# A change to a kernel

A Trainium2 kernel in raw Bass. Each change is traced through the code before it is run; then its result is given, and at the end why.

## The inputs

From the reference program:

~~~python
kernel_name = 'mk_conv_preact_d1_conv_nchw384_9683d1'
_drawn_inputs = setup_inputs
def setup_inputs(seed: int = 0):
    np.random.seed(seed)
    _w = jnp.asarray
    def _rec_inputs():
        import jax
        import jax.numpy as jnp
        _gk = jax.random.key(seed)
        x = -0.0002221 + 1 * jax.random.normal(jax.random.fold_in(_gk, 1), (16, 384, 64, 64), jnp.float32)
        return x
    x = _rec_inputs()
    def _L0_conv_setup():
        import jax, jax.numpy as jnp
        import numpy as np
        DIM = 384
        HEAD_DIM = 32
        NUM_HEADS = DIM // HEAD_DIM
        DOWN = 2
        EPS = 1e-12
        def conv1x1(x, w, b):
            y = jnp.einsum('oc,bchw->bohw', w, x)
            if b is not None:
                y = y + b[None, :, None, None]
            return y
        key = jax.random.key(seed)
        ks = jax.random.split(key, 7)
        s = 1.0 / np.sqrt(DIM)
        x = jax.random.normal(ks[0], (16, DIM, 64, 64), dtype=jnp.float32)
        qk_w = jax.random.normal(ks[1], (2 * DIM, DIM), dtype=jnp.float32) * s
        qk_b = jax.random.normal(ks[2], (2 * DIM,), dtype=jnp.float32) * 0.02
        v_w = jax.random.normal(ks[3], (DIM, DIM), dtype=jnp.float32) * s
        v_b = jax.random.normal(ks[4], (DIM,), dtype=jnp.float32) * 0.02
        proj_w = jax.random.normal(ks[5], (DIM, DIM), dtype=jnp.float32) * s
        proj_b = jax.random.normal(ks[6], (DIM,), dtype=jnp.float32) * 0.02
        temperature = jnp.ones((NUM_HEADS, 1, 1), dtype=jnp.float32)
        return {'x': x, 'qk_w': qk_w, 'qk_b': qk_b, 'v_w': v_w, 'v_b': v_b, 'proj_w': proj_w, 'proj_b': proj_b, 'temperature': temperature}
    _L0_conv_all = _L0_conv_setup()
    _L0_conv_in = {k: v for k, v in _L0_conv_all.items() if k in ('qk_w', 'qk_b', 'v_w', 'v_b', 'proj_w', 'proj_b', 'temperature', )}
    del _L0_conv_all
    return {
        "x": x,
        "L0_conv_qk_w": _L0_conv_in["qk_w"],
        "L0_conv_qk_b": _L0_conv_in["qk_b"],
        "L0_conv_v_w": _L0_conv_in["v_w"],
        "L0_conv_v_b": _L0_conv_in["v_b"],
        "L0_conv_proj_w": _L0_conv_in["proj_w"],
        "L0_conv_proj_b": _L0_conv_in["proj_b"],
        "L0_conv_temperature": _L0_conv_in["temperature"],
    }
def setup_inputs(seed=0):
    import zlib
    import numpy as np
    out = dict(_drawn_inputs(seed))
    spreads = {'L0_conv_temperature': (1.0, 0.6)}
    factors = {'L0_conv_qk_w': 36.521, 'L0_conv_qk_b': 64.0, 'L0_conv_v_b': 22.959}
    for name, (base, spread) in spreads.items():
        noise = np.random.default_rng([zlib.crc32(name.encode()), seed]).standard_normal(out[name].shape)
        drawn = base * np.exp(spread * noise) if base else spread * noise
        out[name] = jnp.asarray(drawn.astype(out[name].dtype))
    for name, factor in factors.items():
        out[name] = (out[name] * factor).astype(out[name].dtype)
    return out
~~~

## The kernel

This version passes the check below. Parts that the changes do not touch are left out, as marked.

~~~python
from contextlib import ExitStack
import concourse.bass as bass
from concourse import mybir
F32 = mybir.dt.float32
F32R = mybir.dt.float32r
I32 = mybir.dt.int32
ALU = mybir.AluOpType
ACT = mybir.ActivationFunctionType
AX = mybir.AxisListType
P = 128
HEAD = 32
POOL = 2
GROUPS = 32
GN_EPS = 1e-5
NORM_EPS = 1e-12
MASKED = -1e30
RSQRT_MAGIC = float(0x5F3759DF)
def conv_attention_program(nc, x, qk_w, qk_b, v_w, v_b, proj_w, proj_b, temperature, out):
    B, C, H, W = x.shape
    NT = C // P
    HW = H * W
    CH = 512
    NCH = HW // CH
    NPOS = HW // (POOL * POOL)
    PCH = NPOS // NCH
    UNITS = NCH * NT
    GP = (C // GROUPS) // NT
    XSLOTS = 2 * NCH
    CG = C + 2
    KQ = 2 * P
    assert PCH == P and NT == 3 and C % GROUPS == 0 and B % 2 == 0 and NCH == 8
    xv = x.rearrange("b (p t) h w -> b p t (h w)", t=NT)
    ov = out.rearrange("b (p t) h w -> b p t (h w)", t=NT)
    TAKE_AT = {7: 0, 8: 1, 9: 2, 10: 3, 12: 4, 15: 5, 18: 6, 21: 7}
    with ExitStack() as ctx:
        def sb(name, shape, dt=F32):
            return ctx.enter_context(nc.sbuf_tensor(name, shape, dt))
        def sem(name):
            return ctx.enter_context(nc.semaphore(name))
        xs = sb("xs", [P, XSLOTS, NT * CH])
# ... lines 41 to 51 left out
        g_hi = sb("g_hi", [P, NT, CG], F32R)
        g_lo = sb("g_lo", [P, NT, CG], F32R)
# ... lines 54 to 60 left out
        ident = sb("ident", [P, P])
        own_head = sb("own_head", [P, P])
        group_avg = sb("group_avg", [P, P])
# ... lines 64 to 83 left out
        mv = cols(2)
        gmv = cols(2)
        dev = cols(1)
        dev2 = cols(1)
        var = cols(1)
        rstd = cols(1)
        negmean = cols(2)
# ... lines 91 to 108 left out
        bp = small2[:, 3:6]
# ... lines 110 to 112 left out
        main_bank = [ctx.enter_context(nc.psum_tensor(f"main{i}", [P, CH], F32)) for i in range(4)]
        bank_a, bank_b, bank_c, bank_d = [
            ctx.enter_context(nc.psum_tensor(f"chain{i}", [P, CH], F32)) for i in range(4)]
# ... lines 116 to 120 left out
        consts_ready = sem("consts_ready")
# ... lines 122 to 138 left out
        dev_ready = sem("dev_ready")
# ... lines 140 to 143 left out
        xT_hi_ready = sem("xT_hi_ready")
        xT_lo_ready = sem("xT_lo_ready")
        gram_done = sem("gram_done")
        g_hi_ready = sem("g_hi_ready")
        g_lo_ready = sem("g_lo_ready")
        g_turned = sem("g_turned")
# ... lines 150 to 165 left out
        p1_lo_ready = sem("p1_lo_ready")
        m_done = sem("m_done")
        m_scaled = sem("m_scaled")
# ... lines 169 to 172 left out
        bias_ready = sem("bias_ready")
        def wait_count(eng, semaphore, value):
            if isinstance(value, int) and value <= 0:
                return
            eng.wait_ge(semaphore, value)
# ... lines 178 to 180 left out
        def fixed(b):
            return Step(b, b % 2, b // 2)
        def following(s, n):
            return Step(s.b + n, (s.parity + n) % 2, s.half + (s.parity + n) // 2)
        def pair(i):
            return Step(2 * i + 1, 1, i), Step(2 * i + 2, 0, i + 1)
        def slot(s, j):
            return NCH * s.parity + j
# ... lines 189 to 192 left out
        SMALL_LOADS = 4 + 2 + 1 + 1 + 1
# ... lines 194 to 208 left out
            def step(s, reloads):
                for j in range(NCH):
                    if j < reloads:
                        reload(s, j)
                    store(s, j)
# ... lines 214 to 233 left out
        def _(pool):
# ... lines 235 to 238 left out
            nc.gpsimd.affine_select(out=ident[:, :], in_=ident[:, :], compare_op=ALU.not_equal, fill=1.0,
                                    base=0, pattern=[[-1, P]], channel_multiplier=1).then_inc(consts_ready, 1)
            for m, width, fill in ((own_head, HEAD, MASKED), (group_avg, GP, 0.0)):
                v = m[:, :].rearrange("p (k w) -> p k w", w=width)
# ... lines 243 to 246 left out
            for m, width, fill in ((own_head, HEAD, MASKED), (group_avg, GP, 0.0)):
                v = m[:, :].rearrange("p (k w) -> p k w", w=width)
                nc.gpsimd.affine_select(out=v, in_=v, compare_op=ALU.is_ge, fill=fill, base=width - 1,
                                        pattern=[[width, P // width], [0, width]],
                                        channel_multiplier=-1).then_inc(consts_ready, 1)
        @block.tensor
        def _(pe):
            def three_passes(dst, lhs, rhs, start, stop, skip=False):
                nc.tensor.matmul(dst, lhs[0], rhs[0], start=start, stop=False, skip_group_check=skip)
                nc.tensor.matmul(dst, lhs[0], rhs[1], start=False, stop=False, skip_group_check=skip)
                return nc.tensor.matmul(dst, lhs[1], rhs[0], start=False, stop=stop, skip_group_check=skip)
            def unit(s, u):
# ... lines 259 to 264 left out
                for t in range(NT):
                    last = three_passes(
                        main_bank[u % 4][:, :],
                        (m_hi[:, s.parity, t, o * P:(o + 1) * P], m_lo[:, s.parity, t, o * P:(o + 1) * P]),
                        (x_hi[:, j % 2, t, :], x_lo[:, j % 2, t, :]), t == 0, t == NT - 1)
                last.then_inc(unit_done, 1)
            def group_mean(s):
                pe.wait_ge(stats_ready, s.b + 1)
                wait_count(pe, m_scaled, NT * s.b)
                wait_count(pe, bias_ready, s.b)
                nc.tensor.matmul(bank_c[:, 0:2], group_avg[:, :], mv, start=True, stop=True)\
                    .then_inc(gmean_done, 1)
            def group_var(s):
                pe.wait_ge(dev_ready, s.b + 1)
                nc.tensor.matmul(bank_d[:, 0:1], group_avg[:, :], dev2, start=True, stop=True)\
                    .then_inc(gvar_done, 1)
            def turn(s, c):
                bank = bank_c if c % 2 == 0 else bank_d
                if c % (NCH // 2) == 0:
                    pe.wait_ge(pooled_ready, 2 * s.b + c // (NCH // 2) + 1)
                if c >= 2:
                    pe.wait_ge(xT_hi_ready, NCH * s.b + c - 1)
                    pe.wait_ge(xT_lo_ready, NCH * s.b + c - 1)
                for t in range(NT):
                    last = nc.tensor.transpose(bank[:, t * P:(t + 1) * P],
                                               pooled[:, t, c * PCH:(c + 1) * PCH], ident[:, :])
                last.then_inc(turned, 1)
            def gram(s, c):
                pe.wait_ge(xT_hi_ready, NCH * s.b + c + 1)
                pe.wait_ge(xT_lo_ready, NCH * s.b + c + 1)
                if c == 0:
                    pe.wait_ge(ones_ready, s.b + 1)
                    pe.wait_ge(zeros_ready, s.b + 1)
                h, l = xT_hi[:, c % 2, :], xT_lo[:, c % 2, :]
                first, final = c == 0, c == NCH - 1
                three_passes(bank_a[:, 0:CG], (h[:, 0:P], l[:, 0:P]), (h[:, 0:CG], l[:, 0:CG]), first, final)
                three_passes(bank_b[:, 0:CG - P], (h[:, P:2 * P], l[:, P:2 * P]),
                             (h[:, P:CG], l[:, P:CG]), first, final, skip=True)
                three_passes(bank_b[:, CG - P:2 * CG - 3 * P], (h[:, 2 * P:3 * P], l[:, 2 * P:3 * P]),
                             (h[:, 2 * P:CG], l[:, 2 * P:CG]), False, final, skip=True)\
                    .then_inc(gram_done, 1)
            def turn_gram(s):
                for ready, g, bank in ((g_hi_ready, g_hi, bank_c), (g_lo_ready, g_lo, bank_d)):
                    pe.wait_ge(ready, s.b + 1)
                    if bank is bank_c:
                        pe.wait_ge(xT_hi_ready, NCH * (s.b + 1))
                        pe.wait_ge(xT_lo_ready, NCH * (s.b + 1))
                    for n, (row, col) in enumerate(((0, 1), (0, 2), (1, 2))):
                        last = nc.tensor.transpose(bank[:, n * P:(n + 1) * P],
                                                   g[:, row, col * P:(col + 1) * P].bitcast(F32), ident[:, :])
                    last.then_inc(g_turned, 1)
            def t_block(s, blk):
                if blk == 0:
                    pe.wait_ge(g_hi_full, s.b + 1)
                    pe.wait_ge(g_lo_full, s.b + 1)
                else:
                    pe.wait_ge(t_hi_ready, NT * s.b + blk)
                    pe.wait_ge(t_lo_ready, NT * s.b + blk)
                for i, dst in enumerate((bank_a[:, 0:KQ], bank_a[:, KQ:2 * KQ], bank_b[:, 0:KQ])):
                    for k in range(NT):
                        last = three_passes(dst, (g_hi[:, k, i * P:(i + 1) * P], g_lo[:, k, i * P:(i + 1) * P]),
                                            (wT_hi[:, k, blk, :], wT_lo[:, k, blk, :]), k == 0, k == NT - 1)
                last.then_inc(t_done, 1)
            def s_block(s, blk):
                pe.wait_ge(t_hi_ready, NT * s.b + blk + 1)
                pe.wait_ge(t_lo_ready, NT * s.b + blk + 1)
                if blk == 0:
                    pe.wait_ge(sums_hi_ready, s.b + 1)
                    pe.wait_ge(sums_lo_ready, s.b + 1)
                if blk == 2:
                    pe.wait_ge(s_read, NT * s.b + 1)
                bank = bank_d if blk == 1 else bank_c
                for w0, dst, c0 in ((0, bank[:, 0:KQ + 2], 0), (P, bank[:, KQ + 2:KQ + 2 + P + 2], P)):
                    for k in range(NT):
                        last = three_passes(dst, (wT_hi[:, k, blk, w0:w0 + P], wT_lo[:, k, blk, w0:w0 + P]),
                                            (t_hi[:, k, c0:KQ + 2], t_lo[:, k, c0:KQ + 2]), k == 0, k == NT - 1)
                last.then_inc(s_done, 1)
            def turn_scores(s):
                pe.wait_ge(s_scaled, s.b + 1)
                for src, bank in ((st, bank_c), (rows, bank_d)):
                    for blk in range(NT):
                        last = nc.tensor.transpose(bank[:, blk * P:(blk + 1) * P], src[:, blk, :], ident[:, :])
                last.then_inc(s_turned, 1)
            def fold_proj(s):
                pe.wait_ge(attn_ready, s.b + 1)
                for blk, bank in enumerate((bank_a, bank_b, bank_d)):
                    nc.tensor.matmul(bank[:, 0:C], attn[:, blk, :], wpT[:, blk, :], start=True, stop=True)\
                        .then_inc(p1_done, 1)
            def fold_value(s):
                pe.wait_ge(p1_hi_ready, NT * (s.b + 1))
                pe.wait_ge(p1_lo_ready, NT * (s.b + 1))
                for t, bank in enumerate((bank_c, bank_a, bank_b)):
                    for blk in range(NT):
                        last = three_passes(bank[:, 0:C], (wv_hi[:, blk, t, :], wv_lo[:, blk, t, :]),
                                            (g_hi[:, blk, 0:C], g_lo[:, blk, 0:C]), blk == 0, blk == NT - 1)
                    last.then_inc(m_done, 1)
                for o in range(NT):
                    for blk in range(NT):
                        for part, g in enumerate((g_hi, g_lo)):
                            last = nc.tensor.matmul(bank_d[:, 2 * o:2 * o + 2], g[:, blk, o * P:(o + 1) * P],
                                                    bv_split[:, blk, :], start=(blk == 0 and part == 0),
                                                    stop=(blk == NT - 1 and part == 1))
                last.then_inc(bias_done, 1)
            def chain(s, u):
                if u == 0:
                    group_mean(s)
                if u == 1:
                    group_var(s)
                if 4 <= u <= 7:
                    gram(s, 2 * (u - 4))
                    gram(s, 2 * (u - 4) + 1)
                if 3 <= u <= 6:
                    turn(s, 2 * (u - 3))
                    turn(s, 2 * (u - 3) + 1)
                if u == 8:
                    turn_gram(s)
                if 10 <= u <= 12:
                    s_block(s, u - 10)
                if 9 <= u <= 11:
                    t_block(s, u - 9)
                if u == 14:
                    turn_scores(s)
                if u == 17:
                    fold_proj(s)
                if u == 19:
                    fold_value(s)
            pe.wait_ge(consts_ready, 3)
            pe.wait_ge(raw_loaded, 16 * 3)
            n = 0
            for blk in range(NT):
                for t in range(NT):
                    bank = main_bank[n % 4]
# ... lines 397 to 399 left out
                    for half, row in ((0, NT + blk), (1, blk)):
                        last = nc.tensor.transpose(bank[:, half * P:(half + 1) * P],
                                                   raw_qk[:, row, :].rearrange("p (c t) -> p t c", t=NT)[:, t, :],
                                                   ident[:, :])
                    last.then_inc(w_transposed, 1)
                    n += 1
            for blk in range(NT):
                bank = (bank_a, bank_b, bank_c)[blk]
                for t in range(NT):
                    last = nc.tensor.transpose(bank[:, t * P:(t + 1) * P],
                                               raw_p[:, t, blk * P:(blk + 1) * P], ident[:, :])
                last.then_inc(w_transposed, 1)
            pe.wait_ge(w_hi_ready, NT * NT + 2 * NT)
            pe.wait_ge(w_lo_ready, NT * NT + NT)
            for u in range(UNITS):
                chain(fixed(0), u)
            def step(s, with_chain=True):
                for u in range(UNITS):
                    if with_chain:
                        chain(following(s, 1), u)
                    unit(s, u)
            step(fixed(0))
            with pe.Fori(0, (B - 2) // 2) as i:
                for s in pair(i):
                    step(s)
            step(fixed(B - 1), with_chain=False)
        @block.scalar
        def _(act):
            def split_hi(s, j):
                act.wait_ge(x_loaded[slot(s, j)], 16 * (s.half + 1))
                if j < 2:
                    act.wait_ge(mean_ready, s.b + 1)
                wait_count(act, unit_done, UNITS * s.b + NT * (j - 1))
                nc.scalar.activation(x_hi[:, j % 2, :, :].rearrange("p t n -> p (t n)"), xs[:, slot(s, j), :],
                                     ACT.Identity, bias=negmean[:, s.parity:s.parity + 1]).then_inc(hi_ready, 1)
            def evacuate(s, u):
                j, o = divmod(u, NT)
                if u == 0:
                    act.wait_ge(bias_ready, s.b + 1)
                if o == 0:
                    wait_count(act, out_stored[j % 2], 16 * ((NCH // 2) * s.b + j // 2))
                act.wait_ge(unit_done, UNITS * s.b + u + 1)
                nc.scalar.activation(staged[:, j % 2, o, :], main_bank[u % 4][:, :], ACT.Identity,
                                     bias=bias[:, NT * s.parity + o:NT * s.parity + o + 1]).then_inc(evacuated, 1)
            def take_squares(s, j):
                act.wait_ge(x_loaded[slot(s, j)], 16 * (s.half + 1))
                if j == 0:
                    act.wait_ge(shift_ready, s.b + 1)
                    wait_count(act, stats_ready, s.b)
                wait_count(act, squares_taken, NCH * s.b + j)
                nc.scalar.activation(squares[:, :], xs[:, slot(s, j), :], ACT.Square, bias=neg_shift,
                                     accum_out=sum_squares[:, j:j + 1]).then_inc(squares_taken, 1)
            def xT_high(s, c):
                act.wait_ge(turned, NCH * s.b + c + 1)
                if c >= 2:
                    act.wait_ge(gram_done, NCH * s.b + c - 1)
                else:
                    wait_count(act, s_done, NT * s.b)
                bank = bank_c if c % 2 == 0 else bank_d
                nc.scalar.activation(xT_hi[:, c % 2, 0:C], bank[:, 0:C], ACT.Copy).then_inc(xT_hi_ready, 1)
            def gram_high(s):
                act.wait_ge(gram_done, NCH * (s.b + 1))
                nc.scalar.activation(g_hi[:, 0, :], bank_a[:, 0:CG], ACT.Copy)
                nc.scalar.activation(g_hi[:, 1, P:CG], bank_b[:, 0:CG - P], ACT.Copy)
                nc.scalar.activation(g_hi[:, 2, 2 * P:CG], bank_b[:, CG - P:2 * CG - 3 * P], ACT.Copy)\
                    .then_inc(g_hi_ready, 1)
            def gram_high_lower(s):
                act.wait_ge(g_turned, 2 * s.b + 1)
                nc.scalar.activation(g_hi[:, 1, 0:P], bank_c[:, 0:P], ACT.Copy)
                nc.scalar.activation(g_hi[:, 2, 0:2 * P], bank_c[:, P:3 * P], ACT.Copy).then_inc(g_hi_full, 1)
                act.wait_ge(g_hi_ready, s.b + 1)
                wait_count(act, s_done, NT * s.b)
                nc.scalar.activation(t_hi[:, :, KQ:KQ + 2], g_hi[:, :, C:CG].bitcast(F32), ACT.Copy)\
                    .then_inc(sums_hi_ready, 1)
            def t_high(s, blk):
                act.wait_ge(t_done, NT * s.b + blk + 1)
                if blk == 0:
                    wait_count(act, s_done, NT * s.b)
                nc.scalar.activation(t_hi[:, 0:2, 0:KQ], bank_a[:, :].rearrange("p (i c) -> p i c", i=2), ACT.Copy)
                nc.scalar.activation(t_hi[:, 2, 0:KQ], bank_b[:, 0:KQ], ACT.Copy).then_inc(t_hi_ready, 1)
            def exps(s):
                act.wait_ge(logits_ready, s.b + 1)
                for blk in range(NT):
                    last = nc.scalar.activation(attn[:, blk, :], logits[:, blk, :], ACT.Exp,
                                                bias=neg_max[:, blk:blk + 1], accum_out=exp_sum[:, blk:blk + 1])
                last.then_inc(exp_done, 1)
            def p1_high(s):
                for blk, bank in enumerate((bank_a, bank_b, bank_d)):
                    act.wait_ge(p1_done, NT * s.b + blk + 1)
                    nc.scalar.activation(g_hi[:, blk, 0:C], bank[:, 0:C], ACT.Copy).then_inc(p1_hi_ready, 1)
            def scale_m(s):
                for t, bank in enumerate((bank_c, bank_a, bank_b)):
                    act.wait_ge(m_done, NT * s.b + t + 1)
                    nc.scalar.activation(m_full[:, t, :], bank[:, 0:C], ACT.Copy, scale=rstd).then_inc(m_scaled, 1)
            def m_high(s):
                for t in range(NT):
                    act.wait_ge(m_full_ready, NT * s.b + t + 1)
                    nc.scalar.activation(m_hi[:, s.parity, t, :], m_full[:, t, :], ACT.Copy).then_inc(m_hi_ready, 1)
            def chain(s, u):
                if 3 <= u <= 6:
                    xT_high(s, 2 * (u - 3))
                    xT_high(s, 2 * (u - 3) + 1)
                if u == 7:
                    gram_high(s)
                if u == 8:
                    gram_high_lower(s)
                if 9 <= u <= 11:
                    t_high(s, u - 9)
                if u == 16:
                    exps(s)
                if u == 17:
                    p1_high(s)
                if u == 19:
                    scale_m(s)
                    m_high(s)
            act.dma_start(raw_qk, qk_w.rearrange("(k p) c -> p k c", p=P)).then_inc(raw_loaded, 16)
            act.dma_start(raw_v, v_w.rearrange("(k p) c -> p k c", p=P)).then_inc(raw_loaded, 16)
            act.dma_start(raw_p, proj_w.rearrange("(p t) d -> p t d", t=NT)).then_inc(raw_loaded, 16)
            with nc.allow_non_contiguous_dma(reason="a few hundred single words, once"):
# ... lines 519 to 525 left out
                act.dma_start(bv, v_b.rearrange("(b p) -> p b", p=P)).then_inc(small_loaded, 16)
                act.dma_start(bp, proj_b.rearrange("(p t) -> p t", t=NT)).then_inc(small_loaded, 16)
                act.dma_start(bq_row[:, :, :].rearrange("p b e -> p (b e)"),
                             qk_b[0:C].rearrange("(a n) -> a n", a=1).to_broadcast([P, C])).then_inc(small_loaded, 16)
# ... lines 530 to 540 left out
                nc.scalar.activation(wv_hi[:, blk, :, :], raw_v[:, blk, :].rearrange("p (c t) -> p t c", t=NT),
                                     ACT.Copy).then_inc(w_hi_ready, 1)
            act.wait_ge(small_loaded, 16 * SMALL_LOADS)
            nc.scalar.activation(bv_split[:, :, 0], bv, ACT.Copy).then_inc(w_hi_ready, 1)
            for u in range(UNITS):
                chain(fixed(0), u)
            split_hi(fixed(0), 0)
            split_hi(fixed(0), 1)
            def step(s, with_chain=True, with_squares=True):
                for u in range(UNITS):
                    if with_chain:
                        chain(following(s, 1), u)
                    evacuate(s, u)
                    j, o = divmod(u, NT)
                    if o == NT - 1:
                        if j + 2 < NCH:
                            split_hi(s, j + 2)
                        elif with_chain:
                            split_hi(following(s, 1), j + 2 - NCH)
                    if with_squares and u in TAKE_AT:
                        take_squares(following(s, 2), TAKE_AT[u])
            for j in range(NCH):
                take_squares(fixed(1), j)
            step(fixed(0))
            with act.Fori(0, (B - 4) // 2) as i:
                for s in pair(i):
                    step(s)
            step(fixed(B - 3))
            step(fixed(B - 2), with_squares=False)
            step(fixed(B - 1), with_chain=False, with_squares=False)
        @block.vector
        def _(dve):
            links = {"base": 0, "count": 0, "setup": 0, "per_image": None}
            def link(ins):
                links["count"] += 1
                ins.then_inc(vec_step, 1)
                dve.wait_ge(vec_step, links["base"] + links["count"])
            def open_links(s):
                links["count"] = 0
                links["base"] = links["setup"] + (0 if links["per_image"] is None else links["per_image"] * s.b)
            def close_links():
                assert links["per_image"] in (None, links["count"])
                links["per_image"] = links["count"]
# ... lines 584 to 593 left out
            def split_lo(s, j):
                dve.wait_ge(hi_ready, NCH * s.b + j + 1)
                nc.vector.scalar_tensor_tensor(
                    out=x_lo[:, j % 2, :, :].rearrange("p t n -> p (t n)"), in0=xs[:, slot(s, j), :],
                    scalar=negmean[:, s.parity:s.parity + 1],
                    in1=x_hi[:, j % 2, :, :].rearrange("p t n -> p (t n)").bitcast(F32),
                    op0=ALU.add, op1=ALU.subtract).then_inc(lo_ready, 1)
            def take_pool(s, j):
                dve.wait_ge(x_loaded[slot(s, j)], 16 * (s.half + 1))
                if j == 0:
                    wait_count(dve, turned, NCH * s.b)
                quads = xs[:, slot(s, j), :].rearrange("p (r a c w) -> p r c a w", a=POOL, w=POOL, c=W // POOL)
                dst = pooled[:, :, j * PCH:(j + 1) * PCH]
                nc.vector.tensor_reduce(dst, quads, AX.XY, ALU.add).then_inc(pool_taken, 1)
                dve.wait_ge(pool_taken, NCH * s.b + j + 1)
                nc.vector.bn_stats(bn[:, j, :], dst).then_inc(bn_taken, 1)
                if j == 0:
                    dve.wait_ge(bn_taken, NCH * s.b + 1)
                    nc.vector.tensor_scalar(neg_shift, bn[:, 0, 1:2], -1.0 / (POOL * POOL), None, ALU.mult)\
                        .then_inc(shift_ready, 1)
            def partition_stats(s):
                n = float(NT * HW)
                dve.wait_ge(bn_taken, NCH * (s.b + 1))
                nc.vector.memset(dev, 0.0)
                link(nc.vector.bn_aggr(pooled_mv, bn[:, :, :].rearrange("p k s -> p (k s)")))
                link(nc.vector.scalar_tensor_tensor(out=off_mean, in0=pooled_mv[:, 0:1], scalar=1.0 / (POOL * POOL),
                                                    in1=neg_shift, op0=ALU.mult, op1=ALU.add))
                dve.wait_ge(squares_taken, NCH * (s.b + 1))
                link(nc.vector.tensor_reduce(all_squares, sum_squares, AX.X, ALU.add))
                link(nc.vector.tensor_tensor(off_mean2, off_mean, off_mean, ALU.mult))
                link(nc.vector.tensor_scalar(mv[:, 0:1], pooled_mv[:, 0:1], 1.0 / (POOL * POOL), None, ALU.mult))
                nc.vector.scalar_tensor_tensor(out=mv[:, 1:2], in0=all_squares, scalar=1.0 / n, in1=off_mean2,
                                               op0=ALU.mult, op1=ALU.subtract).then_inc(stats_ready, 1)
            def group_dev(s):
                dve.wait_ge(gmean_done, s.b + 1)
                dve.wait_ge(stats_ready, s.b + 1)
                link(nc.vector.tensor_copy(gmv, bank_c[:, 0:2]))
                link(nc.vector.tensor_tensor(dev, mv[:, 0:1], gmv[:, 0:1], ALU.subtract))
                nc.vector.tensor_tensor(dev2, dev, dev, ALU.mult).then_inc(dev_ready, 1)
            def group_scale(s):
                dve.wait_ge(gvar_done, s.b + 1)
                link(nc.vector.scalar_tensor_tensor(out=var, in0=bank_d[:, 0:1], scalar=GN_EPS, in1=gmv[:, 1:2],
                                                    op0=ALU.add, op1=ALU.add))
                rsqrt(rstd, var)
                nm = negmean[:, s.parity:s.parity + 1]
                link(nc.vector.tensor_scalar(nm, gmv[:, 0:1], -1.0, None, ALU.mult))
                link(nc.vector.tensor_scalar(pool_scale, rstd, 1.0 / (POOL * POOL), None, ALU.mult))
                nc.vector.tensor_tensor(pool_shift, nm, rstd, ALU.mult).then_inc(mean_ready, 1)
                dve.wait_ge(mean_ready, s.b + 1)
                dve.wait_ge(pool_taken, NCH * (s.b + 1))
                for half in range(2):
                    v = pooled[:, :, half * NPOS // 2:(half + 1) * NPOS // 2]
                    nc.vector.tensor_scalar(v, v, pool_scale, pool_shift, ALU.mult, ALU.add)\
                        .then_inc(pooled_ready, 1)
            def constant_columns(s):
                wait_count(dve, s_done, NT * s.b)
                nc.vector.memset(xT_hi[:, :, C:CG].bitcast(F32), 1.0).then_inc(ones_ready, 1)
                nc.vector.memset(xT_lo[:, :, C:CG].bitcast(F32), 0.0).then_inc(zeros_ready, 1)
            def xT_low(s, c):
                dve.wait_ge(xT_hi_ready, NCH * s.b + c + 1)
                bank = bank_c if c % 2 == 0 else bank_d
                nc.vector.tensor_tensor(xT_lo[:, c % 2, 0:C], bank[:, 0:C], xT_hi[:, c % 2, 0:C].bitcast(F32),
                                        ALU.subtract).then_inc(xT_lo_ready, 1)
            def gram_low(s):
                dve.wait_ge(g_hi_ready, s.b + 1)
                for i, src in ((0, bank_a[:, 0:CG]), (1, bank_b[:, 0:CG - P]), (2, bank_b[:, CG - P:2 * CG - 3 * P])):
                    last = nc.vector.tensor_tensor(g_lo[:, i, i * P:CG], src, g_hi[:, i, i * P:CG].bitcast(F32),
                                                   ALU.subtract)
                last.then_inc(g_lo_ready, 1)
            def gram_low_lower(s):
                dve.wait_ge(g_turned, 2 * s.b + 2)
                nc.vector.tensor_copy(g_lo[:, 1, 0:P], bank_d[:, 0:P])
                nc.vector.tensor_copy(g_lo[:, 2, 0:2 * P], bank_d[:, P:3 * P]).then_inc(g_lo_full, 1)
                dve.wait_ge(g_lo_ready, s.b + 1)
                wait_count(dve, s_done, NT * s.b)
                nc.vector.tensor_copy(t_lo[:, :, KQ:KQ + 2], g_lo[:, :, C:CG]).then_inc(sums_lo_ready, 1)
            def t_low(s, blk):
                dve.wait_ge(t_hi_ready, NT * s.b + blk + 1)
                nc.vector.tensor_tensor(t_lo[:, 0:2, 0:KQ], bank_a[:, :].rearrange("p (i c) -> p i c", i=2),
                                        t_hi[:, 0:2, 0:KQ].bitcast(F32), ALU.subtract)
                nc.vector.tensor_tensor(t_lo[:, 2, 0:KQ], bank_b[:, 0:KQ], t_hi[:, 2, 0:KQ].bitcast(F32),
                                        ALU.subtract).then_inc(t_lo_ready, 1)
            def read_scores(s, blk):
                dve.wait_ge(s_done, NT * s.b + blk + 1)
                if blk == 0:
                    wait_count(dve, m_ready, NT * s.b)
                bank = bank_d if blk == 1 else bank_c
                link(nc.vector.tensor_copy(wsum.rearrange("p (s b) -> p s b", s=2)[:, :, blk],
                                           bank[:, KQ:KQ + P + 3:P + 2]))
                nc.vector.scalar_tensor_tensor(out=st[:, blk, :], in0=bq_row[:, blk, :], scalar=wsum[:, blk:blk + 1],
                                               in1=bank[:, P:2 * P], op0=ALU.mult, op1=ALU.add)
                nc.vector.scalar_tensor_tensor(out=rows[:, blk, :], in0=bank[:, 0:P], scalar=1.0, in1=ident[:, :],
                                               op0=ALU.mult, op1=ALU.mult, accum_out=norm2[:, blk:blk + 1])
                nc.vector.scalar_tensor_tensor(out=logits[:, blk, :], in0=bank[:, KQ + 2:KQ + 2 + P], scalar=1.0,
                                               in1=ident[:, :], op0=ALU.mult, op1=ALU.mult,
                                               accum_out=norm2[:, NT + blk:NT + blk + 1]).then_inc(s_read, 1)
# ... lines 690 to 702 left out
            def make_logits(s):
                dve.wait_ge(s_turned, s.b + 1)
                v = [bank[:, 0:C].rearrange("p (b e) -> p b e", b=NT) for bank in (bank_c, bank_d)]
                link(nc.vector.tensor_tensor(rows, v[1], sum_q.unsqueeze(2).to_broadcast([P, NT, P]), ALU.mult))
                link(nc.vector.tensor_tensor(rows, v[0], rows, ALU.add))
                for blk in range(NT):
                    last = nc.vector.scalar_tensor_tensor(out=logits[:, blk, :], in0=rows[:, blk, :],
                                                          scalar=rq_temp[:, blk:blk + 1], in1=own_head[:, :],
                                                          op0=ALU.mult, op1=ALU.add)
                link(last)
                nc.vector.tensor_reduce(neg_max, logits, AX.X, ALU.max, negate=True).then_inc(logits_ready, 1)
            def normalise_attn(s):
                dve.wait_ge(exp_done, s.b + 1)
                link(nc.vector.reciprocal(exp_sum, exp_sum))
                nc.vector.tensor_tensor(attn, attn, exp_sum.unsqueeze(2).to_broadcast([P, NT, P]), ALU.mult)\
                    .then_inc(attn_ready, 1)
            def p1_low(s):
                for blk, bank in enumerate((bank_a, bank_b, bank_d)):
                    dve.wait_ge(p1_hi_ready, NT * s.b + blk + 1)
                    nc.vector.tensor_tensor(g_lo[:, blk, 0:C], bank[:, 0:C], g_hi[:, blk, 0:C].bitcast(F32),
                                            ALU.subtract).then_inc(p1_lo_ready, 1)
            def add_identity(s):
                for t in range(NT):
                    dve.wait_ge(m_scaled, NT * s.b + t + 1)
                    d = m_full[:, t, t * P:(t + 1) * P]
                    nc.vector.tensor_tensor(d, d, ident[:, :], ALU.add).then_inc(m_full_ready, 1)
            def m_low(s):
                for t in range(NT):
                    dve.wait_ge(m_hi_ready, NT * s.b + t + 1)
                    nc.vector.tensor_tensor(m_lo[:, s.parity, t, :], m_full[:, t, :],
                                            m_hi[:, s.parity, t, :].bitcast(F32), ALU.subtract).then_inc(m_ready, 1)
            def make_bias(s):
                dve.wait_ge(bias_done, s.b + 1)
                link(nc.vector.tensor_reduce(bias_raw, bank_d[:, 0:2 * NT].rearrange("p (o h) -> p o h", h=2),
                                             AX.X, ALU.add))
                nc.vector.scalar_tensor_tensor(out=bias[:, NT * s.parity:NT * (s.parity + 1)], in0=bias_raw,
                                               scalar=gmv[:, 0:1], in1=bp, op0=ALU.add, op1=ALU.add)\
                    .then_inc(bias_ready, 1)
            def chain(s, u):
                if u == 0:
                    open_links(s)
                    partition_stats(s)
                    group_dev(s)
                    constant_columns(s)
                if u == 1:
                    group_scale(s)
                if 3 <= u <= 6:
                    xT_low(s, 2 * (u - 3))
                    xT_low(s, 2 * (u - 3) + 1)
                if u == 7:
                    gram_low(s)
                if u == 8:
                    gram_low_lower(s)
                if 9 <= u <= 11:
                    t_low(s, u - 9)
                if 10 <= u <= 12:
                    read_scores(s, u - 10)
                if u == 12:
                    scale_scores(s)
                if u == 14:
                    make_logits(s)
                if u == 16:
                    normalise_attn(s)
                if u == 17:
                    p1_low(s)
                if u == 19:
                    add_identity(s)
                    m_low(s)
                    make_bias(s)
                    close_links()
            for j in range(NCH):
                take_pool(fixed(0), j)
            dve.wait_ge(small_loaded, 16 * SMALL_LOADS)
            link(nc.vector.tensor_scalar(n_bias, kq_bias_flat, float(NPOS), None, ALU.mult))
            for n in range(NT * NT):
                blk, t = divmod(n, NT)
                dve.wait_ge(w_hi_ready, n + 1)
                nc.vector.tensor_tensor(wT_lo[:, t, blk, :], main_bank[n % 4][:, 0:KQ],
                                        wT_hi[:, t, blk, :].bitcast(F32), ALU.subtract).then_inc(w_lo_ready, 1)
            for blk in range(NT):
                dve.wait_ge(w_hi_ready, NT * NT + NT + blk + 1)
                nc.vector.tensor_tensor(wv_lo[:, blk, :, :], raw_v[:, blk, :].rearrange("p (c t) -> p t c", t=NT),
                                        wv_hi[:, blk, :, :].bitcast(F32), ALU.subtract).then_inc(w_lo_ready, 1)
            dve.wait_ge(w_hi_ready, NT * NT + 2 * NT + 1)
            nc.vector.tensor_tensor(bv_split[:, :, 1], bv, bv_split[:, :, 0].bitcast(F32), ALU.subtract)\
                .then_inc(w_lo_ready, 1)
            links["setup"] = links["count"]
            dve.wait_ge(consts_ready, 3)
            for u in range(UNITS):
                chain(fixed(0), u)
            split_lo(fixed(0), 0)
            split_lo(fixed(0), 1)
            for j in range(NCH):
                take_pool(fixed(1), j)
            def step(s, with_chain=True, with_stats=True):
                for u in range(UNITS):
                    j, o = divmod(u, NT)
                    if with_chain:
                        chain(following(s, 1), u)
                    if o == NT - 1:
                        if j + 2 < NCH:
                            split_lo(s, j + 2)
                        elif with_chain:
                            split_lo(following(s, 1), j + 2 - NCH)
                    if with_stats and u in TAKE_AT:
                        take_pool(following(s, 2), TAKE_AT[u])
# ... lines 809 to 815 left out
_INS = ["x", "L0_conv_qk_w", "L0_conv_qk_b", "L0_conv_v_w", "L0_conv_v_b", "L0_conv_proj_w", "L0_conv_proj_b",
        "L0_conv_temperature"]
def kernel(**inputs):
# ... lines 819 to 824 left out
    for name in _INS:
        a = np.ascontiguousarray(inputs[name])
        arrays[name] = a
        args.append(nc.dram_tensor(name, a.shape, mb.dt.from_np(a.dtype), kind="ExternalInput").ap())
    y = nc.dram_tensor("y", inputs["x"].shape, mb.dt.float32, kind="ExternalOutput").ap()
# ... lines 830 to 833 left out
~~~

## The check

Each version is built for the chip and then run in the instruction-level simulator with its race detector on. The run must end, and the outputs must be finite and agree with the reference within bounds. A version can fail by a data race, a semaphore race, a deadlock, NaN or inf, wrong values, a read of memory that it has not written, or a refusal by the build. The simulator fills memory that was never written with NaN and refuses most reads of bytes that still belong to an earlier tile.

## Change 1, to the kernel above

~~~diff
--- before.py
+++ after.py
@@ -31,7 +31,7 @@
     assert PCH == P and NT == 3 and C % GROUPS == 0 and B % 2 == 0 and NCH == 8
     xv = x.rearrange("b (p t) h w -> b p t (h w)", t=NT)
     ov = out.rearrange("b (p t) h w -> b p t (h w)", t=NT)
-    TAKE_AT = {7: 0, 8: 1, 9: 2, 10: 3, 12: 4, 15: 5, 18: 6, 21: 7}
+    TAKE_AT = {8: 0, 9: 1, 10: 2, 11: 3, 13: 4, 16: 5, 19: 6, 21: 7}
     with ExitStack() as ctx:
         def sb(name, shape, dt=F32):
             return ctx.enter_context(nc.sbuf_tensor(name, shape, dt))
@@ -270,18 +270,20 @@
                 last.then_inc(unit_done, 1)
             def group_mean(s):
                 pe.wait_ge(stats_ready, s.b + 1)
-                wait_count(pe, m_scaled, NT * s.b)
-                wait_count(pe, bias_ready, s.b)
-                nc.tensor.matmul(bank_c[:, 0:2], group_avg[:, :], mv, start=True, stop=True)\
+                wait_count(pe, p1_lo_ready, NT * s.b)
+                nc.tensor.matmul(bank_d[:, 8:10], group_avg[:, :], mv, start=True, stop=True)\
                     .then_inc(gmean_done, 1)
             def group_var(s):
                 pe.wait_ge(dev_ready, s.b + 1)
-                nc.tensor.matmul(bank_d[:, 0:1], group_avg[:, :], dev2, start=True, stop=True)\
+                wait_count(pe, bias_ready, s.b)
+                nc.tensor.matmul(bank_d[:, 10:11], group_avg[:, :], dev2, start=True, stop=True)\
                     .then_inc(gvar_done, 1)
             def turn(s, c):
                 bank = bank_c if c % 2 == 0 else bank_d
                 if c % (NCH // 2) == 0:
                     pe.wait_ge(pooled_ready, 2 * s.b + c // (NCH // 2) + 1)
+                if c == 0:
+                    wait_count(pe, m_scaled, NT * s.b)
                 if c >= 2:
                     pe.wait_ge(xT_hi_ready, NCH * s.b + c - 1)
                     pe.wait_ge(xT_lo_ready, NCH * s.b + c - 1)
@@ -303,16 +305,13 @@
                 three_passes(bank_b[:, CG - P:2 * CG - 3 * P], (h[:, 2 * P:3 * P], l[:, 2 * P:3 * P]),
                              (h[:, 2 * P:CG], l[:, 2 * P:CG]), False, final, skip=True)\
                     .then_inc(gram_done, 1)
-            def turn_gram(s):
-                for ready, g, bank in ((g_hi_ready, g_hi, bank_c), (g_lo_ready, g_lo, bank_d)):
-                    pe.wait_ge(ready, s.b + 1)
-                    if bank is bank_c:
-                        pe.wait_ge(xT_hi_ready, NCH * (s.b + 1))
-                        pe.wait_ge(xT_lo_ready, NCH * (s.b + 1))
-                    for n, (row, col) in enumerate(((0, 1), (0, 2), (1, 2))):
-                        last = nc.tensor.transpose(bank[:, n * P:(n + 1) * P],
-                                                   g[:, row, col * P:(col + 1) * P].bitcast(F32), ident[:, :])
-                    last.then_inc(g_turned, 1)
+            def turn_gram(s, ready, g, bank):
+                pe.wait_ge(ready, s.b + 1)
+                pe.wait_ge(xT_lo_ready, NCH * (s.b + 1))
+                for n, (row, col) in enumerate(((0, 1), (0, 2), (1, 2))):
+                    last = nc.tensor.transpose(bank[:, n * P:(n + 1) * P],
+                                               g[:, row, col * P:(col + 1) * P].bitcast(F32), ident[:, :])
+                last.then_inc(g_turned, 1)
             def t_block(s, blk):
                 if blk == 0:
                     pe.wait_ge(g_hi_full, s.b + 1)
@@ -350,7 +349,7 @@
                 for blk, bank in enumerate((bank_a, bank_b, bank_d)):
                     nc.tensor.matmul(bank[:, 0:C], attn[:, blk, :], wpT[:, blk, :], start=True, stop=True)\
                         .then_inc(p1_done, 1)
-            def fold_value(s):
+            def fold_value(s, with_next):
                 pe.wait_ge(p1_hi_ready, NT * (s.b + 1))
                 pe.wait_ge(p1_lo_ready, NT * (s.b + 1))
                 for t, bank in enumerate((bank_c, bank_a, bank_b)):
@@ -358,6 +357,8 @@
                         last = three_passes(bank[:, 0:C], (wv_hi[:, blk, t, :], wv_lo[:, blk, t, :]),
                                             (g_hi[:, blk, 0:C], g_lo[:, blk, 0:C]), blk == 0, blk == NT - 1)
                     last.then_inc(m_done, 1)
+                if with_next:
+                    pe.wait_ge(dev_ready, s.b + 2)
                 for o in range(NT):
                     for blk in range(NT):
                         for part, g in enumerate((g_hi, g_lo)):
@@ -365,29 +366,32 @@
                                                     bv_split[:, blk, :], start=(blk == 0 and part == 0),
                                                     stop=(blk == NT - 1 and part == 1))
                 last.then_inc(bias_done, 1)
-            def chain(s, u):
-                if u == 0:
-                    group_mean(s)
+            def chain(s, u, with_next=True):
+                if 2 <= u <= 9:
+                    gram(s, u - 2)
                 if u == 1:
-                    group_var(s)
-                if 4 <= u <= 7:
-                    gram(s, 2 * (u - 4))
-                    gram(s, 2 * (u - 4) + 1)
-                if 3 <= u <= 6:
-                    turn(s, 2 * (u - 3))
-                    turn(s, 2 * (u - 3) + 1)
-                if u == 8:
-                    turn_gram(s)
-                if 10 <= u <= 12:
-                    s_block(s, u - 10)
-                if 9 <= u <= 11:
-                    t_block(s, u - 9)
-                if u == 14:
+                    turn(s, 0)
+                    turn(s, 1)
+                if 2 <= u <= 7:
+                    turn(s, u)
+                if u == 10:
+                    turn_gram(s, g_hi_ready, g_hi, bank_c)
+                if u == 11:
+                    turn_gram(s, g_lo_ready, g_lo, bank_d)
+                if 13 <= u <= 15:
+                    s_block(s, u - 13)
+                if 12 <= u <= 14:
+                    t_block(s, u - 12)
+                if u == 17:
                     turn_scores(s)
-                if u == 17:
+                if u == 20:
                     fold_proj(s)
-                if u == 19:
-                    fold_value(s)
+                if u == 22:
+                    if with_next:
+                        group_mean(following(s, 1))
+                    fold_value(s, with_next)
+                if u == 23 and with_next:
+                    group_var(following(s, 1))
             pe.wait_ge(consts_ready, 3)
             pe.wait_ge(raw_loaded, 16 * 3)
             n = 0
@@ -411,17 +415,21 @@
                 last.then_inc(w_transposed, 1)
             pe.wait_ge(w_hi_ready, NT * NT + 2 * NT)
             pe.wait_ge(w_lo_ready, NT * NT + NT)
+            group_mean(fixed(0))
+            group_var(fixed(0))
             for u in range(UNITS):
                 chain(fixed(0), u)
-            def step(s, with_chain=True):
+            def step(s, with_chain=True, with_next=True):
                 for u in range(UNITS):
                     if with_chain:
-                        chain(following(s, 1), u)
+                        chain(following(s, 1), u, with_next)
                     unit(s, u)
             step(fixed(0))
-            with pe.Fori(0, (B - 2) // 2) as i:
+            with pe.Fori(0, (B - 4) // 2) as i:
                 for s in pair(i):
                     step(s)
+            step(fixed(B - 3))
+            step(fixed(B - 2), with_next=False)
             step(fixed(B - 1), with_chain=False)
         @block.scalar
         def _(act):
@@ -496,20 +504,22 @@
                     act.wait_ge(m_full_ready, NT * s.b + t + 1)
                     nc.scalar.activation(m_hi[:, s.parity, t, :], m_full[:, t, :], ACT.Copy).then_inc(m_hi_ready, 1)
             def chain(s, u):
-                if 3 <= u <= 6:
-                    xT_high(s, 2 * (u - 3))
-                    xT_high(s, 2 * (u - 3) + 1)
-                if u == 7:
+                if u == 1:
+                    xT_high(s, 0)
+                    xT_high(s, 1)
+                if 2 <= u <= 7:
+                    xT_high(s, u)
+                if u == 9:
                     gram_high(s)
-                if u == 8:
+                if u == 10:
                     gram_high_lower(s)
-                if 9 <= u <= 11:
-                    t_high(s, u - 9)
-                if u == 16:
+                if 12 <= u <= 14:
+                    t_high(s, u - 12)
+                if u == 18:
                     exps(s)
-                if u == 17:
+                if u == 20:
                     p1_high(s)
-                if u == 19:
+                if u == 22:
                     scale_m(s)
                     m_high(s)
             act.dma_start(raw_qk, qk_w.rearrange("(k p) c -> p k c", p=P)).then_inc(raw_loaded, 16)
@@ -544,6 +554,8 @@
             nc.scalar.activation(bv_split[:, :, 0], bv, ACT.Copy).then_inc(w_hi_ready, 1)
             for u in range(UNITS):
                 chain(fixed(0), u)
+                if 8 <= u < 8 + NCH:
+                    take_squares(fixed(1), u - 8)
             split_hi(fixed(0), 0)
             split_hi(fixed(0), 1)
             def step(s, with_chain=True, with_squares=True):
@@ -559,8 +571,6 @@
                             split_hi(following(s, 1), j + 2 - NCH)
                     if with_squares and u in TAKE_AT:
                         take_squares(following(s, 2), TAKE_AT[u])
-            for j in range(NCH):
-                take_squares(fixed(1), j)
             step(fixed(0))
             with act.Fori(0, (B - 4) // 2) as i:
                 for s in pair(i):
@@ -627,12 +637,12 @@
             def group_dev(s):
                 dve.wait_ge(gmean_done, s.b + 1)
                 dve.wait_ge(stats_ready, s.b + 1)
-                link(nc.vector.tensor_copy(gmv, bank_c[:, 0:2]))
+                link(nc.vector.tensor_copy(gmv, bank_d[:, 8:10]))
                 link(nc.vector.tensor_tensor(dev, mv[:, 0:1], gmv[:, 0:1], ALU.subtract))
                 nc.vector.tensor_tensor(dev2, dev, dev, ALU.mult).then_inc(dev_ready, 1)
             def group_scale(s):
                 dve.wait_ge(gvar_done, s.b + 1)
-                link(nc.vector.scalar_tensor_tensor(out=var, in0=bank_d[:, 0:1], scalar=GN_EPS, in1=gmv[:, 1:2],
+                link(nc.vector.scalar_tensor_tensor(out=var, in0=bank_d[:, 10:11], scalar=GN_EPS, in1=gmv[:, 1:2],
                                                     op0=ALU.add, op1=ALU.add))
                 rsqrt(rstd, var)
                 nm = negmean[:, s.parity:s.parity + 1]
@@ -736,39 +746,43 @@
                 link(nc.vector.tensor_reduce(bias_raw, bank_d[:, 0:2 * NT].rearrange("p (o h) -> p o h", h=2),
                                              AX.X, ALU.add))
                 nc.vector.scalar_tensor_tensor(out=bias[:, NT * s.parity:NT * (s.parity + 1)], in0=bias_raw,
-                                               scalar=gmv[:, 0:1], in1=bp, op0=ALU.add, op1=ALU.add)\
+                                               scalar=negmean[:, s.parity:s.parity + 1], in1=bp,
+                                               op0=ALU.subtract, op1=ALU.add)\
                     .then_inc(bias_ready, 1)
-            def chain(s, u):
+            def chain(s, u, with_next=True):
                 if u == 0:
                     open_links(s)
-                    partition_stats(s)
-                    group_dev(s)
                     constant_columns(s)
                 if u == 1:
-                    group_scale(s)
-                if 3 <= u <= 6:
-                    xT_low(s, 2 * (u - 3))
-                    xT_low(s, 2 * (u - 3) + 1)
-                if u == 7:
+                    xT_low(s, 0)
+                    xT_low(s, 1)
+                if 2 <= u <= 7:
+                    xT_low(s, u)
+                if u == 9:
                     gram_low(s)
-                if u == 8:
+                if u == 11:
                     gram_low_lower(s)
-                if 9 <= u <= 11:
-                    t_low(s, u - 9)
-                if 10 <= u <= 12:
-                    read_scores(s, u - 10)
-                if u == 12:
+                if 12 <= u <= 14:
+                    t_low(s, u - 12)
+                if 13 <= u <= 15:
+                    read_scores(s, u - 13)
+                if u == 15:
                     scale_scores(s)
-                if u == 14:
+                if u == 17:
                     make_logits(s)
-                if u == 16:
+                if u == 19:
                     normalise_attn(s)
-                if u == 17:
+                if u == 20:
                     p1_low(s)
-                if u == 19:
+                if u == 22:
+                    if with_next:
+                        partition_stats(following(s, 1))
+                        group_dev(following(s, 1))
                     add_identity(s)
                     m_low(s)
                     make_bias(s)
+                if u == 23 and with_next:
+                    group_scale(following(s, 1))
                     close_links()
             for j in range(NCH):
                 take_pool(fixed(0), j)
@@ -786,19 +800,22 @@
             dve.wait_ge(w_hi_ready, NT * NT + 2 * NT + 1)
             nc.vector.tensor_tensor(bv_split[:, :, 1], bv, bv_split[:, :, 0].bitcast(F32), ALU.subtract)\
                 .then_inc(w_lo_ready, 1)
+            dve.wait_ge(consts_ready, 3)
+            partition_stats(fixed(0))
+            group_dev(fixed(0))
+            group_scale(fixed(0))
             links["setup"] = links["count"]
-            dve.wait_ge(consts_ready, 3)
             for u in range(UNITS):
                 chain(fixed(0), u)
+                if 8 <= u < 8 + NCH:
+                    take_pool(fixed(1), u - 8)
             split_lo(fixed(0), 0)
             split_lo(fixed(0), 1)
-            for j in range(NCH):
-                take_pool(fixed(1), j)
             def step(s, with_chain=True, with_stats=True):
                 for u in range(UNITS):
                     j, o = divmod(u, NT)
                     if with_chain:
-                        chain(following(s, 1), u)
+                        chain(following(s, 1), u, with_stats)
                     if o == NT - 1:
                         if j + 2 < NCH:
                             split_lo(s, j + 2)
~~~

### Trace

1. The hunks, in order:
 - `TAKE_AT`: takes of image s+2 shift to u=8,9,10,11,13,16,19,21.
 - `group_mean`/`group_var`: outputs move to `bank_d[:, 8:10]` and `bank_d[:, 10:11]`; the `m_scaled` wait goes, a `p1_lo_ready` wait comes, `bias_ready` moves to `group_var`.
 - `turn`: for c=0 gains an `m_scaled` wait.
 - `turn_gram`: one call per half, without the `xT_hi_ready` wait.
 - `fold_value`: `dev_ready` wait before the bias matmuls.
 - PE chain and step: new units; next image's statistics at u=22 and 23; shorter loop.
 - ScalarE: new units; image 1's squares inside the setup chain.
 - VectorE: new `gmv`/`var` sources, `make_bias` scalar from `negmean`, new chain, statistics of image 0 in setup, `links` moved.

2. Takes. In step s the chain is for c=s+1. `take_pool(s+2, 0)` runs at u=8 and waits `turned` >= 8(s+2), that is all turns of s+1. These are issued at u=1 (c=0,1) to u=7 (c=7), so the wait is met by earlier units. Does the last take precede its use? Take 7 is at u=21 and `partition_stats(following(s, 1))` at u=22 on the same engine, waiting `bn_taken` and `squares_taken`. ScalarE takes its square at u=21 after `evacuate(s, 21)`, which needs PE unit 21, ahead of PE's u=22. The reload of slot 7 comes after `store(s, 5)`; the bodies of `reload` and `store` are left out, but take 7 stays at u=21 and every other take moves later. No cycle appears.

3. `neg_shift`, `bn`, `sum_squares`. Take 0 of s+2 overwrites `neg_shift`; its last readers are `partition_stats(s+1)`, one step earlier, and the squares of s+1, which that function waited for. `take_squares(s+2, 0)` waits `stats_ready` >= s+2, the count after `partition_stats(s+1)`. In setup, image 1 needs `stats_ready` 1, raised before the chain. Closed.

4. bank_d at u=22, for c=0. PE `group_mean(1)` waits `stats_ready` 2 and `p1_lo_ready` 3. p1_low's last read of bank_d is done, and each p1_low waited for ScalarE's `p1_hi_ready`, so both readers are covered. VectorE copies `bank_d[:, 8:10]` under `link`, forms `dev2`, raises `dev_ready` to 2. PE's bias matmuls wait `dev_ready` >= s.b + 2 = 2 before touching `bank_d[:, 0:6]`. Does `start=True` spoil another group? A start clears bits, not data, over the bank (the Trainium skill, PSUM page), and the mean is one complete matmul already read. Within the bias, groups o=0,1,2 run one after another, as each finishes before the next starts.

5. `group_var(c+1)` at u=23 waits `bias_ready` >= c+1, after `make_bias(c)` has read the bank. Then `bank_d[:, 10:11]` is read by `group_scale`, whose later `pooled_ready` is awaited by `turn(c+1, 0)`; turn 1, the next bank_d writer, follows on PE. No overlapping access to that bank.

6. Removed `m_scaled` wait. It protected bank_a, bank_b and bank_c against `scale_m`. Now `turn(s, 0)` has `wait_count(pe, m_scaled, NT * s.b)`, all three blocks, and it is the first PE write to any of them in the chain (u=1; gram starts at u=2). Equal cover.

7. Does PE u=22 deadlock with VectorE u=22? PE: group_mean, three folds, wait dev, bias. VectorE: stats, wait gmean, dev, then `add_identity` (wait m_scaled), `m_low`, `make_bias`. ScalarE: `scale_m` waits `m_done`. PE's first wait needs stats, with nothing from PE u=22; every later wait follows an earlier increment. At u=23 `group_var` needs `bias_ready`, then `group_scale` needs `gvar_done`. It ends.

8. Single-buffered values now rewritten early. `rstd`: `scale=rstd` for image c is read by ScalarE at u=22; `group_scale(c+1)` comes on VectorE after `add_identity` waited `m_scaled` 3(c+1). Safe. `gmv`: `group_dev(c+1)` overwrites it before `make_bias(c)`. The new scalar is `negmean[:, s.parity...]` with `ALU.subtract`: bias_raw - (-mean) + bp, the old sum. `group_scale(c+1)` writes the other parity. That other parity is image s's; ScalarE's final `split_hi(s, 7)` is at u=17 and `split_lo(s, 7)` waited for it. `mv` and `dev2` are rewritten only after `gmean_done` and `gvar_done` were awaited. `scale_scores` and `rsqrt` are left out, but both are issued on VectorE, and scale_scores at u=15 precedes the rewrite.

9. `pooled` is normalised at u=23 for c+1, after the takes at u<=21 and after `bn_taken` was awaited; turns wait `pooled_ready`.

10. Turn/gram interleave. u=1: turns 0 and 1. u=2: gram(0), turn(2). ScalarE `xT_high(2)` waits `gram_done` >= 8s+1, gram(0), issued before turn(2). Turn(2) waits hi and lo counts 8s+1. Middle: u=5 has gram(3), turn(5); xT_high(5) needs gram_done 8s+4, met. Last: u=9 has gram(7), and ScalarE `gram_high` at u=9 waits 8(s+1). gram(0)'s ones and zeros come from VectorE u=0.

11. `turn_gram` without the `xT_hi_ready` wait. The eighth `xT_lo_ready` follows a VectorE wait on the eighth `xT_hi_ready`, so ScalarE's reads of both banks are ordered by transitivity. `g_turned` still counts hi (2s+1) then lo (2s+2); VectorE waits 2s+2 at u=11, where PE issues the second half after g_lo from u=9. Closed.

12. Scores: t_block at u=12..14, s_block at 13..15, same relative order. make_logits 17, exps 18, normalise 19, fold_proj 20: each producer is at the same or an earlier unit. `attn_ready` for u=20 comes from u=19.

13. Links. Setup now counts image 0's statistics before `links["setup"] = links["count"]`. Each closed chain holds the scores, the next image's stats, dev and scale; the count is equal for every image. The last chain with `with_next` False skips `close_links`, and nothing opens after it. The VectorE outer loop is left out; `with_stats` is also what gates takes of s+2, so it must be False exactly at s=B-2.

14. PE loop: step 0, six pairs (s=1..12), 13, 14 with `with_next=False`, 15 without chain. `dev_ready` reaches 16, from images 0..15; the last wanted is in chain 14, value 16. Setup: PE waits `w_lo_ready` 12, raised before VectorE waits `gmean_done`; bank_d was unused there. The squares of image 0 lie in left-out ScalarE lines ahead of its chain.

15. Forecast: no fault was found. The riskiest new access is `group_mean` writing bank_d beside the pending bias group; it is closed by `pe.wait_ge(dev_ready, s.b + 2)` and `wait_count(pe, bias_ready, s.b)`. The residual risk sits in the left-out lines. The version is expected to pass.

Verdict before the run: it passes the check (chance of passing: 86 in 100).

### Result

The version passed the check.

## Why change 1 passed

A near version read memory that it had not written, or went out of bounds:

~~~text
RuntimeError: Attempt to read data for psum tensor chain3 (id: 8) accessed memory that's uninitialized
~~~

From that version to this one:

~~~diff
--- before.py
+++ after.py
@@ -638,10 +638,10 @@
                 dve.wait_ge(gmean_done, s.b + 1)
                 dve.wait_ge(stats_ready, s.b + 1)
-                link(nc.vector.tensor_copy(gmv, bank_c[:, 0:2]))
+                link(nc.vector.tensor_copy(gmv, bank_d[:, 8:10]))
                 link(nc.vector.tensor_tensor(dev, mv[:, 0:1], gmv[:, 0:1], ALU.subtract))
                 nc.vector.tensor_tensor(dev2, dev, dev, ALU.mult).then_inc(dev_ready, 1)
             def group_scale(s):
                 dve.wait_ge(gvar_done, s.b + 1)
-                link(nc.vector.scalar_tensor_tensor(out=var, in0=bank_d[:, 0:1], scalar=GN_EPS, in1=gmv[:, 1:2],
+                link(nc.vector.scalar_tensor_tensor(out=var, in0=bank_d[:, 10:11], scalar=GN_EPS, in1=gmv[:, 1:2],
                                                     op0=ALU.add, op1=ALU.add))
                 rsqrt(rstd, var)
~~~

The rule is from the code and the message: a reader must name the bank and columns its producer wrote. `group_mean` now writes `bank_d[:, 8:10]` and `group_var` writes `bank_d[:, 10:11]`; `group_dev` and `group_scale` read exactly those.

In the near version PE writes the same new columns, but VectorE still reads `bank_c[:, 0:2]` and `bank_d[:, 0:1]`. The message names chain3, which is `bank_d`. The printed setup transposes write `bank_a`, `bank_b` and `bank_c`, and the first statistics write only columns 8 to 10 of `bank_d`, so column 0 is unwritten at the first `group_scale`. The stale `bank_c` read comes earlier without an error, because that bank already holds transposed projection weights; `gmean_done` says nothing about which bytes were written. On a chip, wrong statistics would likely follow (not run).

The other tight place is the shared bank. The bias matmuls use `bank_d[:, 0:6]`, held back by `pe.wait_ge(dev_ready, s.b + 2)` until VectorE has copied the mean. `group_var` then waits `bias_ready`. By the Trainium skill's PSUM page, `first_mm` clears bits and not data, and each of these groups finishes before the next starts, so none loses a partial sum.

The trace in hindsight. The forecast was right. Steps 4 and 5 decided it: they pair the columns written, 8:10 and 10:11, with the columns read, and order the bank's users. Step 14's "bank_d was unused there" is the fact that exposes the near version.

One slip, in step 13: with_stats "must be False exactly at s=B-2". It must be False at B-1 as well, since `if with_stats and u in TAKE_AT` is not under `with_chain` and would take an image that does not exist.

Steps 2, 8, 13 and 14 leaned on left-out code: `reload` and `store`, `rsqrt` and `scale_scores`, the VectorE outer loop, and the squares of image 0. The pass settles those doubts for the simulator.

To carry over. When a matmul result moves to another PSUM bank or other columns, match every reader's slice to the new destination, and ask for the first trip whether the old slice was ever written. Then check the waits that keep the new bank's other users apart.
